# A change to a kernel

A Trainium2 kernel in raw Bass. Each change is traced through the code before it is run; then its result is given, and at the end why.

## The inputs

From the reference program:

~~~python
kernel_name = 'mk_prb_d1_jaxref_r8_e9d5bd'
_drawn_inputs = setup_inputs
def setup_inputs(seed: int=0):
    np.random.seed(seed)
    _w = jnp.asarray
    def _L0_attn_setup():
        import jax, jax.numpy as jnp
        import numpy as np
        EMB, KDIM, B, S = (128, 64, 8, 256)
        key = jax.random.key(seed)
        kx, kq, kk, kv1, kv2 = jax.random.split(key, 5)
        def xavier(k, shape):
            fan_in, fan_out = shape
            lim = (6.0 / (fan_in + fan_out)) ** 0.5
            return jax.random.uniform(k, shape, jnp.float32, -lim, lim)
        return {'x': jax.random.normal(kx, (B, S, EMB), jnp.float32), 'w_q': xavier(kq, (EMB, KDIM)), 'w_k': xavier(kk, (EMB, KDIM)), 'w_v1': xavier(kv1, (EMB, KDIM)), 'w_v2': xavier(kv2, (KDIM, EMB))}
    _L0_attn_in = _L0_attn_setup()
    def _L0_ffn_setup():
        import jax, jax.numpy as jnp
        import numpy as np
        E = 16
        H = 128
        F = 256
        TOP_K = 1
        B, S = (2, 128)
        key = jax.random.key(seed)
        ks = jax.random.split(key, 7)
        s = 0.02
        return {'hidden_states': jax.random.normal(ks[0], (B, S, H), jnp.float32), 'w_router': jax.random.normal(ks[1], (E, H), jnp.float32) * s, 'gate_up_proj': jax.random.normal(ks[2], (E, H, 2 * F), jnp.float32) * s, 'down_proj': jax.random.normal(ks[3], (E, F, H), jnp.float32) * s, 'w_gate': jax.random.normal(ks[4], (F, H), jnp.float32) * s, 'w_up': jax.random.normal(ks[5], (F, H), jnp.float32) * s, 'w_down': jax.random.normal(ks[6], (H, F), jnp.float32) * s}
    _L0_ffn_in = _L0_ffn_setup()
    _d = {'L0_attn_x': _L0_attn_in['x'], 'L0_attn_w_q': _L0_attn_in['w_q'], 'L0_attn_w_k': _L0_attn_in['w_k'], 'L0_attn_w_v1': _L0_attn_in['w_v1'], 'L0_attn_w_v2': _L0_attn_in['w_v2'], 'L0_ffn_w_router': _L0_ffn_in['w_router'], 'L0_ffn_gate_up_proj': _L0_ffn_in['gate_up_proj'], 'L0_ffn_down_proj': _L0_ffn_in['down_proj'], 'L0_ffn_w_gate': _L0_ffn_in['w_gate'], 'L0_ffn_w_up': _L0_ffn_in['w_up'], 'L0_ffn_w_down': _L0_ffn_in['w_down']}
    _x0 = _d['L0_attn_x']
    _d['L0_attn_x'] = jax.random.normal(jax.random.fold_in(jax.random.key(seed), 1), (4, 1024, 128), dtype=_x0.dtype)
    del _x0
    return _d
def setup_inputs(seed=0):
    import zlib
    import numpy as np
    out = dict(_drawn_inputs(seed))
    spreads = {}
    factors = {'L0_ffn_w_router': 8.0,
     'L0_ffn_gate_up_proj': 8.0,
     'L0_ffn_down_proj': 8.0,
     'L0_ffn_w_gate': 6.961,
     'L0_ffn_w_up': 6.905,
     'L0_ffn_w_down': 6.879}
    for name, (base, spread) in spreads.items():
        noise = np.random.default_rng([zlib.crc32(name.encode()), seed]).standard_normal(out[name].shape)
        drawn = base * np.exp(spread * noise) if base else spread * noise
        out[name] = jnp.asarray(drawn.astype(out[name].dtype))
    for name, factor in factors.items():
        out[name] = (out[name] * factor).astype(out[name].dtype)
    return out
~~~

## The kernel

This version passes the check below. Parts that the changes do not touch are left out, as marked.

~~~python
from contextlib import ExitStack
import numpy as np
import concourse.bass as bass
import concourse.mybir as mybir
from concourse.alu_op_type import AluOpType as ALU
ACT = mybir.ActivationFunctionType
AX = mybir.AxisListType
F32 = mybir.dt.float32
F32R = mybir.dt.float32r
BF16 = mybir.dt.bfloat16
I32 = mybir.dt.int32
U32 = mybir.dt.uint32
P = 128
GT = 4
GC = GT * P
EPS = 1e-5
MASKED = -3.0e38
NO_TOKEN = 1 << 20
def build(nc, x, w_small, w_gate_up, w_down, scratch, out):
    B, S, EMB = x.shape
    NT = B * S // P
    NG = NT // GT
    BT = S // P
    BG = BT // GT
    NE, FE = w_down.shape[1], w_down.shape[2]
    KD = 64
    FC = FE // P
    NS = scratch.shape[0] // P
    NP = NS // 2
    ROW = P + 1
    VR = P + NE
    EB = NE // B
# ... lines 33 to 38 left out
    WS = V20 + P
    assert w_small.shape[1] == WS
    STEPS = GT + 2 * GT
    with ExitStack() as ctx:
# ... lines 43 to 59 left out
        rows = sb("rows", [P, NT, ROW])
        qk_all = sb("qk_all", [P, NT * P])
        vr_all = sb("vr_all", [P, NT, VR])
        weh = sb("weh", [P, NE, 2 * FE], F32R)
        we_raw = nc.alloc_sbuf_tensor_at("we_raw", [P, NE, 2 * FE], F32, offset=top[0])
        wel = sb("wel", [P, NE, 2 * FE], F32R)
# ... lines 66 to 69 left out
        before = sb("before", [P, P], BF16)
        onesb = sb("onesb", [P, P], BF16)
        lastf = sb("lastf", [P, NE])
# ... lines 73 to 77 left out
        highest, score = sb("highest", [P, NT]), sb("score", [P, NT])
        onehot = sb("onehot", [P, NT, NE], BF16)
# ... lines 80 to 85 left out
        q_raw = sb("q_raw", [P, S])
        q_hl = sb("q_hl", [P, S], F32R)
        k_raw = sb("k_raw", [P, S])
        k_hi, k_lo = sb("k_hi", [P, S], F32R), sb("k_lo", [P, S], F32R)
        negmax, den, rden = sb("negmax", [P, BT]), sb("den", [P, BT]), sb("rden", [P, BT])
# ... lines 91 to 101 left out
        (xn, xth, xtl, sg, h), (hot_eq, hot_sel, hot_first) = [a[2 * n:2 * n + 2] for n in range(5)], a[10:]
# ... lines 103 to 117 left out
        def psum(name, cols):
            return ctx.enter_context(nc.psum_tensor(name, [P, cols], F32))
# ... lines 120 to 122 left out
        def sem(name, n=None):
            if n is None:
                return ctx.enter_context(nc.semaphore(name))
            return [ctx.enter_context(nc.semaphore(f"{name}{i}")) for i in range(n)]
# ... lines 127 to 132 left out
        ln_step, var_ready, rstd_ready = sem("ln_step"), sem("var_ready"), sem("rstd_ready")
        xn_ready, rows_kept, xt_done = sem("xn_ready", 2), sem("rows_kept", 2), sem("xt_done", 2)
# ... lines 135 to 139 left out
        top_ready, tanh_ready, score_ready = sem("top_ready"), sem("tanh_ready"), sem("score_ready")
        hot_step, onehot_ready = sem("hot_step"), sem("onehot_ready")
        weh_ready, wel_ready = sem("weh_ready"), sem("wel_ready")
# ... lines 143 to 145 left out
        raw_ready, q_hi_ready, q_lo_ready = sem("raw_ready"), sem("q_hi_ready"), sem("q_lo_ready")
        k_hi_ready, k_lo_ready = sem("k_hi_ready"), sem("k_lo_ready")
        s_done, max_ready, exp_done = sem("s_done"), sem("max_ready"), sem("exp_done")
        pt_done, pt_ready, pv_done = sem("pt_done"), sem("pt_ready"), sem("pv_done")
        rden_ready, att_added, out_written = sem("rden_ready", 2), sem("att_added", 2), sem("out_written")
        xe_loaded, ids_kept = sem("xe_loaded", 2), sem("ids_kept")
        xet_done, xeh_ready, xel_ready = sem("xet_done"), sem("xeh_ready"), sem("xel_ready")
        egu_done, esg_ready, eh_ready = sem("egu_done"), sem("esg_ready"), sem("eh_ready")
        eht_done, eht_ready = sem("eht_done"), sem("eht_ready")
        ey_done, y_ready, y_added = sem("ey_done"), sem("y_ready"), sem("y_added", 2)
        primed = [ffn_done, *xt_done, *rows_kept, *h_ready, *shared_added, *vr_kept, *qk_kept, s_done, k_lo_ready,
                  pv_done, pt_done, *rden_ready, exp_done, pt_ready, *att_added]
        out_rows = out.rearrange("b s e -> (b s) e")
        out_tiles = out_rows.rearrange("(t p) e -> p t e", p=P)
        x_tiles = x.rearrange("b (t p) e -> p (b t) e", p=P)
        block = ctx.enter_context(nc.Block())
        def flat(ap):
            return ap.rearrange("p a b -> p (a b)")
        def spread(ap, n):
            return ap[:, :, None].to_broadcast([ap.shape[0], ap.shape[1], n])
        def repeat(ap, n):
            return ap[:, None, :].to_broadcast([ap.shape[0], n, ap.shape[1]])
        def phase_a(eng, step, between=None):
            step(0, True)
            with eng.Fori(1, B - 1) as b:
                step(b, True)
            if between:
                between()
            step(B - 1, False)
        def phase_c(eng, first_half, second_half, routing=None):
            first_half(0, True)
            if routing:
                routing()
            with eng.Fori(1, B) as b:
                second_half(b - 1, b)
                first_half(b, False)
            second_half(B - 1, None)
        def phase_d(eng, step):
            for p in range(4):
                step(p, p % 2)
            with eng.Fori(2, NP // 2 - 1) as i:
                for q in range(2):
                    step(2 * i + q, q, True)
            for p in range(NP - 2, NP + 2):
                step(p, p % 2)
        def live(p, loop):
            return loop or 0 <= p < NP
        @block.sync
        def _(sp):
# ... lines 195 to 209 left out
            def load_raw(col):
                for half in range(2):
                    at_half = slice(half * KD, (half + 1) * KD)
                    sp.dma_start(q_raw[at_half, :], qk_all[0:KD, bass.ds(col, S)]).then_inc(raw_ready, 16)
                    sp.dma_start(k_raw[at_half, :], qk_all[KD:P, bass.ds(col, S)]
                                 ).then_inc(raw_ready, 16)
            def store(t):
                sp.dma_start(out_tiles[:, bass.ds(t, GT), :], res[:, bass.ds(t, GT), :]).then_inc(out_written, 16)
            for u in range(2):
                sp.wait_ge(qk_kept[u], FIRST + 1)
            load_raw(0)
            for u in range(2):
                sp.wait_ge(qk_kept[u], FIRST + B)
            with sp.Fori(1, B) as b:
                col = sp.snap(b * S)
                out_tile = [sp.snap((b - 1) * BT + g * GT) for g in range(BG)]
                sp.wait_ge(k_lo_ready, FIRST + 2 * b)
                load_raw(col)
                for g in range(BG):
                    sp.wait_ge(att_added[g], FIRST + b)
                    store(out_tile[g])
            for g in range(BG):
                sp.wait_ge(att_added[g], FIRST + B)
                store((B - 1) * BT + g * GT)
            sp.wait_ge(row_sent, 16 * NT)
            def load_rows(first_slot, q):
                sp.dma_start(xe[q][:, :, :],
                             scratch[bass.ds(first_slot, 2 * P), :].rearrange("(v p) r -> p v r", p=P)
                             ).then_inc(xe_loaded[q], 16)
            for q in range(2):
                load_rows(q * 2 * P, q)
            with sp.Fori(1, NP // 2) as i:
                first_slot = [sp.snap((2 * i + q) * 2 * P) for q in range(2)]
                used = [sp.snap(2 * i + q - 1) for q in range(2)]
                for q in range(2):
                    sp.wait_ge(xet_done, used[q])
                    sp.wait_ge(ids_kept, used[q])
                    load_rows(first_slot[q], q)
            sp.wait_ge(out_written, 16 * B * BG)
            sp.wait_ge(scratch_blank, 16)
            for q in range(2):
                sp.wait_ge(y_added[q], 16 * NP)
        @block.gpsimd
        def _(pool):
# ... lines 254 to 260 left out
            def rsqrt(b):
                pool.wait_ge(var_ready, b + 1)
                t = bass.ds(b * BT, BT)
                pool.tensor_tensor(ln[7][:, t], ln[6][:, t], minus_half[:, :], ALU.pow).then_inc(rstd_ready, 1)
# ... lines 265 to 281 left out
            pool.affine_select(out=upto[:, :, :], in_=upto[:, :, :], compare_op=ALU.is_ge, fill=0.0, base=0,
                               pattern=[[1, NE], [-1, NE]], channel_multiplier=0).then_inc(const_made, 1)
            pool.iota(lastf[:, :], pattern=[[-1, NE]], base=NE, channel_multiplier=0,
                      allow_small_or_imprecise_dtypes=True).then_inc(const_made, 1)
            pool.iota(slotno[:, :], pattern=[[1, NS]], base=0, channel_multiplier=0,
                      allow_small_or_imprecise_dtypes=True).then_inc(const_made, 1)
            pool.iota(rows[:, :, P].bitcast(I32), pattern=[[P, NT]], base=0, channel_multiplier=1
                      ).then_inc(const_made, 1)
            def step(b, more):
                if more:
                    rsqrt(b + 1)
                for u in range(2):
                    t0 = (2 * b + u) * GT
                    pool.wait_ge(score_ready, 2 * b + u + 1)
                    pool.tensor_tensor(rows[:, bass.ds(t0, GT), 0:P], xn[u][:, :, :],
                                       spread(score[:, bass.ds(t0, GT)], P), ALU.mult
                                       ).then_inc(rows_kept[u], 1)
            phase_a(pool, step)
            step_no = [0]
            def done(ins):
                step_no[0] += 1
                ins.then_inc(rt_step, 1)
                pool.wait_ge(rt_step, step_no[0])
            def sum_to_first(part, n):
                while n > 1:
                    n //= 2
# ... lines 308 to 338 left out
            for u in range(2):
                pool.wait_ge(rows_kept[u], FIRST + B)
            for t in range(NT):
                pool.indirect_dma_start(scratch, bass.IndirectOffsetOnAxis(ap=slot[:, t:t + 1], axis=0),
                                        rows[:, t, :], None).then_inc(row_sent, 16)
            pool.wait_ge(out_written, 16 * B * BG)
            for p in range(-AHEAD, NP):
                if p + AHEAD < NP:
                    load = p + AHEAD
                    pool.wait_ge(xe_loaded[load % 2], 16 * (load // 2 + 1))
                    pool.tensor_copy(ids[:, 2 * load:2 * load + 2], xe[load % 2][:, :, P].bitcast(U32)
                                     ).then_inc(ids_kept, 1)
                if p >= 0:
                    pool.wait_ge(ids_kept, p + 1)
                    pool.wait_ge(y_ready, p + 1)
                    for v in range(2):
# ... lines 355 to 360 left out
        def _(dve):
            mean_e, m2_e, mean_o, m2_o = (stats[:, :, i] for i in (1, 2, 4, 5))
            total, mean, diff, sq, m2, both, var, rstd = ln
            LN_STEPS = BT + 6
            def statistics(b):
                for t in range(BT):
                    dve.bn_stats(flat(stats[:, bass.ds(b * BT + t, 1), :]), flat(res[:, bass.ds(b * BT + t, 1), :])
                                 ).then_inc(ln_step, 1)
                t = bass.ds(b * BT, BT)
                n0 = b * LN_STEPS
                dve.wait_ge(ln_step, n0 + BT)
                dve.tensor_tensor(total[:, t], mean_e[:, t], mean_o[:, t], ALU.add).then_inc(ln_step, 1)
                dve.tensor_tensor(diff[:, t], mean_e[:, t], mean_o[:, t], ALU.subtract).then_inc(ln_step, 1)
                dve.tensor_tensor(m2[:, t], m2_e[:, t], m2_o[:, t], ALU.add).then_inc(ln_step, 1)
                dve.wait_ge(ln_step, n0 + BT + 3)
                dve.tensor_scalar(mean[:, t], total[:, t], 0.5, None, ALU.mult).then_inc(ln_step, 1)
                dve.tensor_tensor(sq[:, t], diff[:, t], diff[:, t], ALU.mult).then_inc(ln_step, 1)
                dve.wait_ge(ln_step, n0 + BT + 5)
                dve.scalar_tensor_tensor(out=both[:, t], in0=sq[:, t], scalar=P / 4, in1=m2[:, t], op0=ALU.mult,
                                         op1=ALU.add).then_inc(ln_step, 1)
                dve.wait_ge(ln_step, n0 + BT + 6)
                dve.tensor_scalar(var[:, t], both[:, t], 1.0 / P, EPS, ALU.mult, ALU.add).then_inc(var_ready, 1)
            def normalize(b, u):
                t0 = (2 * b + u) * GT
                dve.wait_ge(xt_done[u], FIRST + b)
                dve.wait_ge(rows_kept[u], FIRST + b)
                dve.wait_ge(rstd_ready, b + 1)
                for t in range(GT):
                    last = dve.tensor_scalar(xn[u][:, t, :], flat(res[:, bass.ds(t0 + t, 1), :]),
                                             mean[:, bass.ds(t0 + t, 1)], rstd[:, bass.ds(t0 + t, 1)],
                                             ALU.subtract, ALU.mult)
                last.then_inc(xn_ready[u], 1)
            def xt_lo(b, u):
                dve.wait_ge(xth_ready[u], b + 1)
                dve.tensor_tensor(xtl[u][:, :], acc[u][:, :], xth[u][:, :].bitcast(F32), ALU.subtract
                                  ).then_inc(xtl_ready[u], 1)
            def hidden(b, u, c):
                g = 2 * b + u
                dve.wait_ge(sg_ready[c], g + 1)
                dve.wait_ge(ffn_done, FIRST + g)
                dve.tensor_tensor(h[c][:, :], sg[c][:, :], big[c][:, GC:2 * GC], ALU.mult).then_inc(h_ready[c], 1)
            def add_shared(b, u):
                g = 2 * b + u
                dve.wait_ge(ffn_done, FIRST + g + 1)
                r = flat(res[:, bass.ds(g * GT, GT), :])
                dve.tensor_tensor(r, acc[u][:, :], r, ALU.add).then_inc(shared_added[u], 1)
            def top_logit(b, u):
                g = 2 * b + u
                dve.wait_ge(vr_kept[u], FIRST + 2 * b + 2)
                dve.tensor_reduce(highest[:, bass.ds(g * GT, GT)], vr_all[:, bass.ds(g * GT, GT), P:VR], AX.X,
                                  ALU.max).then_inc(top_ready, 1)
            def to_score(b, u):
                s = score[:, bass.ds((2 * b + u) * GT, GT)]
                dve.wait_ge(tanh_ready, 2 * b + u + 1)
                dve.tensor_scalar(s, s, 0.5, 0.5, ALU.mult, ALU.add).then_inc(score_ready, 1)
            def choose(b):
                t = bass.ds(b * BT, BT)
                eq, sel, first = hot_eq[:, :, :], hot_sel[:, :, :], hot_first[:, :]
                dve.wait_ge(top_ready, 2 * b + 2)
                dve.tensor_tensor(eq, vr_all[:, t, P:VR], spread(highest[:, t], NE), ALU.is_equal
                                  ).then_inc(hot_step, 1)
                dve.wait_ge(hot_step, 3 * b + 1)
                dve.tensor_tensor(sel, eq, repeat(lastf[:, :], BT), ALU.mult).then_inc(hot_step, 1)
                dve.wait_ge(hot_step, 3 * b + 2)
                dve.tensor_reduce(first, sel, AX.X, ALU.max).then_inc(hot_step, 1)
                dve.wait_ge(hot_step, 3 * b + 3)
                dve.tensor_tensor(onehot[:, t, :], sel, spread(first, NE), ALU.is_equal).then_inc(onehot_ready, 1)
            def weights_lo(b, k):
                e = EB * b + k
                dve.wait_ge(weh_ready, e + 1)
                dve.tensor_tensor(flat(wel[:, bass.ds(e, 1), :]), flat(we_raw[:, bass.ds(e, 1), :]),
                                  flat(weh[:, bass.ds(e, 1), :]).bitcast(F32), ALU.subtract
                                  ).then_inc(wel_ready, 1)
            dve.wait_ge(x_loaded[0], 16)
            statistics(0)
            dve.wait_ge(ws_loaded, 16)
            dve.tensor_copy(wsh[:, P:DOWN0], ws_raw[:, P:DOWN0]).then_inc(ws_hi, 1)
            for u in range(2):
# ... lines 439 to 446 left out
            dve.wait_ge(x_loaded[1], 16)
            dve.wait_ge(const_made, CONSTS)
            def step(b, more):
                first = isinstance(b, int) and b == 0
                if more:
                    statistics(b + 1)
                if not first:
                    add_shared(b - 1, 1)
                top_logit(b, 0)
                hidden(b, 0, 0)
                to_score(b, 0)
                xt_lo(b, 1)
                hidden(b, 0, 1)
                if more:
                    normalize(b + 1, 0)
                top_logit(b, 1)
                weights_lo(b, 0)
                to_score(b, 1)
                add_shared(b, 0)
                hidden(b, 1, 0)
                weights_lo(b, 1)
                if more:
                    xt_lo(b + 1, 0)
                choose(b)
                weights_lo(b, 2)
                hidden(b, 1, 1)
                if more:
                    normalize(b + 1, 1)
                weights_lo(b, 3)
                if first:
                    for n in range(2, B):
                        dve.wait_ge(x_loaded[n], 16)
            def split_lo(b, half):
                cols = slice(half * S // 2, (half + 1) * S // 2)
                dve.wait_ge(q_hi_ready, 2 * b + half + 1)
                dve.scalar_tensor_tensor(out=q_hl[KD:P, cols], in0=q_raw[KD:P, cols], scalar=float(KD) ** -0.5,
                                         in1=q_hl[KD:P, cols].bitcast(F32), op0=ALU.mult, op1=ALU.subtract
                                         ).then_inc(q_lo_ready, 1)
                dve.wait_ge(k_hi_ready, 2 * b + half + 1)
                dve.tensor_tensor(k_lo[:, cols], k_raw[:, cols], k_hi[:, cols].bitcast(F32),
                                  ALU.subtract).then_inc(k_lo_ready, 1)
            def split_first():
                for half in range(2):
                    split_lo(0, half)
            phase_a(dve, step, split_first)
            add_shared(B - 1, 1)
            def row_max(b, i):
                dve.wait_ge(s_done, FIRST + b * BT + i + 1)
                dve.tensor_reduce(negmax[:, i:i + 1], big[i % 2][:, 0:(i + 1) * P], AX.X, ALU.max,
                                  negate=True).then_inc(max_ready, 1)
            def add_attention(b, g):
                dve.wait_ge(exp_done, FIRST + b * BT + (g + 1) * GT)
                dve.reciprocal(rden[:, g * GT:(g + 1) * GT], den[:, g * GT:(g + 1) * GT]
                               ).then_inc(rden_ready[g], 1)
                dve.wait_ge(rden_ready[g], FIRST + b + 1)
                dve.wait_ge(pv_done, FIRST + b * STEPS + (STEPS if g else GT))
                for t in range(GT):
                    r = flat(res[:, bass.ds(b * BT + g * GT + t, 1), :])
                    last = dve.scalar_tensor_tensor(
                        out=r, in0=acc[g][:, t * P:(t + 1) * P], scalar=rden[:, g * GT + t:g * GT + t + 1],
                        in1=r, op0=ALU.mult, op1=ALU.add)
                last.then_inc(att_added[g], 1)
            def first_half(b, first):
                if first:
                    for i in range(GT + 1):
                        row_max(b, i)
                row_max(b, GT + 1)
                if not first:
                    add_attention(b - 1, 1)
                for i in range(GT + 2, BT):
                    row_max(b, i)
            def second_half(b, following):
                add_attention(b, 0)
                if following is not None:
                    for half in range(2):
                        split_lo(following, half)
                    for i in range(GT + 1):
                        row_max(following, i)
            phase_c(dve, first_half, second_half)
            add_attention(B - 1, 1)
            def step(p, q, loop=False):
                if live(p - 1, loop):
                    dve.wait_ge(eht_done, p)
                    dve.wait_ge(ey_done, max(p - 2, 0) if not loop else p - 2)
                    dve.tensor_copy(eht[1 - q][:, :, :, :].rearrange("p v c t -> p (v c t)"), mid[1][:, :]
                                    ).then_inc(eht_ready, 1)
                if live(p, loop):
                    dve.wait_ge(esg_ready, p + 1)
                    dve.tensor_tensor(eh[q][:, :, :], esg[q][:, :, :],
                                      big[q][:, :].rearrange("p (v f) -> p v f", v=2)[:, :, FE:2 * FE],
                                      ALU.mult).then_inc(eh_ready, 1)
                if live(p + 2, loop):
                    rows_lo(p + 2, q)
# ... lines 540 to 547 left out
        def _(act):
# ... lines 549 to 572 left out
            def step(b, more):
                keep(b, 0)
                score_tanh(b, 0)
                gate(b, 0, 0)
                xt_hi(b, 1)
                gate(b, 0, 1)
                if isinstance(b, int):
                    act.wait_ge(we_loaded[b], 16)
                weights_hi(b, 0)
                keep(b, 1)
                score_tanh(b, 1)
                weights_hi(b, 1)
                gate(b, 1, 0)
                if more:
                    xt_hi(b + 1, 0)
                weights_hi(b, 2)
                gate(b, 1, 1)
                weights_hi(b, 3)
                if isinstance(b, int) and b == 0:
                    for n in range(1, B - 1):
                        act.wait_ge(we_loaded[n], 16)
            def split_hi(b, half):
                cols = slice(half * S // 2, (half + 1) * S // 2)
                act.wait_ge(raw_ready, 64 * b + 64)
                act.wait_ge(s_done, FIRST + b * BT)
                act.mul(q_hl[:, cols], q_raw[:, cols], float(KD) ** -0.5).then_inc(q_hi_ready, 1)
                act.copy(k_hi[:, cols], k_raw[:, cols]).then_inc(k_hi_ready, 1)
            def split_first():
                for half in range(2):
                    split_hi(0, half)
            act.wait_ge(v12_done, 1)
            act.copy(wsh[:, 0:P], mid[1][:, 0:P]).then_inc(v12_hi, 1)
            xt_hi(0, 0)
            phase_a(act, step, split_first)
            def exp(b, i):
                act.wait_ge(max_ready, b * BT + i + 1)
                if not (isinstance(b, int) and b == 0):
                    act.wait_ge(pt_done, FIRST + (b - 1) * STEPS + (i if i < GT else GT + i) + 1)
                act.wait_ge(rden_ready[i // GT], FIRST + b)
                act.activation(prob[i][:, 0:(i + 1) * P], big[i % 2][:, 0:(i + 1) * P], ACT.Exp,
                               bias=negmax[:, i:i + 1], accum_out=den[:, i:i + 1]).then_inc(exp_done, 1)
            def keep_pt(b, n):
                _, c0 = block_of(n)
                act.wait_ge(pt_done, FIRST + b * STEPS + n + 1)
                act.wait_ge(pv_done, FIRST + b * STEPS + max(n - 1, 0))
                act.copy(pt[n % 2][:, c0:GC], mid[n % 2][:, c0:GC]).then_inc(pt_ready, 1)
            def first_half(b, first):
                if first:
                    for u in range(2):
                        act.wait_ge(shared_added[u], FIRST + B)
                        act.wait_ge(rows_kept[u], FIRST + B)
                    for n in range(2):
                        act.wait_ge(ranked, 1)
                        act.copy(flat((rt_ranks, rt_counts)[n][:, :, :]), mid[n][:, 0:NT * NE]
                                 ).then_inc(ranks_kept, 1)
                    for i in range(GT + 1):
                        exp(b, i)
                keep_pt(b, 0)
                for n in range(1, GT):
                    keep_pt(b, n)
                    exp(b, GT + n)
            def second_half(b, following):
                for n in range(GT, STEPS):
                    keep_pt(b, n)
                    if following is not None:
                        if n in (GT, GT + 1):
                            split_hi(following, n - GT)
                        if n > GT + 3:
                            exp(following, n - GT - 4)
                if following is not None:
                    exp(following, GT)
            phase_c(act, first_half, second_half)
            def step(p, q, loop=False):
                if live(p - 2, loop):
                    act.wait_ge(ey_done, p - 1)
                    act.wait_ge(y_added[q], 16 * (p - 2 - q))
                    act.copy(flat(y[q][:, :, :]), acc[q][:, 0:2 * P]).then_inc(y_ready, 1)
                if live(p, loop):
                    act.wait_ge(egu_done, 2 * p + 2)
                    act.wait_ge(eh_ready, max(p - 1, 0) if not loop else p - 1)
                    act.activation(esg[q][:, :, :], big[q][:, :].rearrange("p (v f) -> p v f", v=2)[:, :, 0:FE],
                                   ACT.Silu).then_inc(esg_ready, 1)
                if live(p + 2, loop):
                    rows_hi(p + 2, q)
# ... lines 657 to 663 left out
        def _(pe):
# ... lines 665 to 669 left out
            def small(a0, a1):
                return wsh[:, a0:a1], wsl[:, a0:a1]
# ... lines 672 to 706 left out
            def step(b, more):
                project_x(b, 0)
                if not (isinstance(b, int) and b == 0):
                    down(b - 1, 1)
                gate_up(b, 0, 0)
                transpose_x(b, 1)
                gate_up(b, 0, 1)
                project_x(b, 1)
                down(b, 0)
                gate_up(b, 1, 0)
                if more:
                    transpose_x(b + 1, 0)
                gate_up(b, 1, 1)
# ... lines 720 to 736 left out
            def scores(b, i):
                if i % GT == 0:
                    pe.wait_ge(q_lo_ready, 2 * b + i // GT + 1)
                    pe.wait_ge(k_lo_ready, FIRST + 2 * b + i // GT + 1)
                pe.wait_ge(exp_done, FIRST + b * BT + max(i - 1, 0))
                q = q_hl[:, i * P:(i + 1) * P]
                for k0 in range(0, (i + 1) * P, GC):
                    k1 = min(k0 + GC, (i + 1) * P)
                    dst = big[i % 2][:, k0:k1]
                    pe.matmul(dst, q, k_hi[:, k0:k1], start=True, stop=False)
                    if k1 == (i + 1) * P:
                        pe.matmul(big[i % 2][:, i * P:k1], identb[:, :], causal[:, :], start=False, stop=False)
                    last = pe.matmul(dst, q, k_lo[:, k0:k1], start=False, stop=True)
                last.then_inc(s_done, 1)
            def transposes(b, n):
                kb, c0 = block_of(n)
                g = 0 if n < GT else 1
                pe.wait_ge(exp_done, FIRST + b * BT + (g + 1) * GT)
                pe.wait_ge(pt_ready, FIRST + b * STEPS + max(n - 1, 0))
                for r in range(c0 // P, GT):
                    last = pe.transpose(mid[n % 2][:, r * P:(r + 1) * P],
                                        prob[g * GT + r][:, kb * P:(kb + 1) * P], identf[:, :])
                last.then_inc(pt_done, 1)
            def weigh(b, n):
                kb, c0 = block_of(n)
                g = 0 if n < GT else 1
                if kb == 0:
                    pe.wait_ge(att_added[g], FIRST + b)
                pe.wait_ge(pt_ready, FIRST + b * STEPS + n + 1)
                v = flat(vr_all[:, bass.ds(b * BT + kb, 1), 0:P])
                for r in range(c0 // P, GT):
                    cols = slice(r * P, (r + 1) * P)
                    last = pe.matmul(acc[g][:, cols], pt[n % 2][:, cols], v, start=kb == 0 and r == 0,
                                     stop=True, skip_group_check=True)
                last.then_inc(pv_done, 1)
            def first_half(b, first):
                if first:
                    for i in range(GT + 1):
                        scores(b, i)
                    pe.wait_ge(ranks_kept, 2)
                transposes(b, 0)
                for n in range(GT):
                    if n + 1 < GT:
                        transposes(b, n + 1)
                        scores(b, GT + 1 + n)
                    weigh(b, n)
            def second_half(b, following):
                transposes(b, GT)
                for n in range(GT, STEPS):
                    if n + 1 < STEPS:
                        transposes(b, n + 1)
                    if following is not None and n >= GT + 3:
                        scores(following, n - GT - 3)
                    weigh(b, n)
            phase_c(pe, first_half, second_half)
            def experts(p):
                word = pe.value_load(step_experts[0:1, bass.ds(p, 1)], min_val=0, max_val=(1 << 4 * CODE) - 1)
                e = [pe.snap((word >> n * CODE) & (NE - 1)) for n in range(4)]
                return e[:2], e[2:]
            def transpose_rows(p, q):
                pe.wait_ge(xe_loaded[q], 8 * (p - q) + 16)
                pe.wait_ge(xel_ready, p)
                for v in range(2):
                    last = pe.transpose(mid[0][:, v * P:(v + 1) * P], xe[q][:, v, 0:P], identf[:, :])
                last.then_inc(xet_done, 1)
# ... lines 802 to 817 left out
            def down(p, q, e):
# ... lines 819 to 825 left out
                last.then_inc(ey_done, 1)
            def step(p, q, loop=False):
                e, e_before = experts(p)
                if live(p, loop):
                    gate_up(p, q, 0, e, loop)
                if live(p - 2, loop):
                    down(p - 2, q, e_before)
                if live(p, loop):
                    gate_up(p, q, 1, e, loop)
                if live(p - 1, loop):
                    transpose_hidden(p - 1, 1 - q)
                if live(p + 2, loop):
                    transpose_rows(p + 2, q)
            pe.wait_ge(wel_ready, NE)
            pe.wait_ge(wed_loaded, 16)
            pe.wait_ge(experts_ready, 1)
            pe.wait_ge(att_added[1], FIRST + B)
            for q in range(2):
                transpose_rows(q, q)
            phase_d(pe, step)
CONSTS = 11
ROUND = float(1 << 23)
CODE = 4
AHEAD = 4
FIRST = 1
def block_of(n):
    kb = n if n < GT else n - GT
    return kb, (kb if n < GT else max(kb - GT, 0)) * P
def kernel(L0_attn_x, L0_attn_w_q, L0_attn_w_k, L0_attn_w_v1, L0_attn_w_v2, L0_ffn_w_router,
# ... lines 855 to 858 left out
    F = L0_ffn_w_down.shape[1]
    E = L0_ffn_down_proj.shape[0]
# ... lines 861 to 872 left out
    args = [nc.dram_tensor(n, a.shape, F32, kind="ExternalInput").ap() for n, a in arrays.items()]
    scratch = nc.dram_tensor("scratch", (slot_tiles * P, P + 1), F32, kind="Internal").ap()
    out = nc.dram_tensor("out", x.shape, F32, kind="ExternalOutput").ap()
# ... lines 876 to 878 left out
~~~

## The check

Each version is built for the chip and then run in the instruction-level simulator with its race detector on. The run must end, and the outputs must be finite and agree with the reference within bounds. A version can fail by a data race, a semaphore race, a deadlock, NaN or inf, wrong values, a read of memory that it has not written, or a refusal by the build. The simulator fills memory that was never written with NaN and refuses most reads of bytes that still belong to an earlier tile. The race detector takes semaphore waits and drains, with what follows from them, as order. Queue order serves between TensorE's matmuls and transposes, except in the row-tile case below; on another engine it does not order a compute instruction's write after an earlier compute instruction's read, whatever the distance. It also counts as data races, when nothing orders them, two engines on one PSUM bank and 32-partition quadrant, reads included; two matmuls from different row tiles of one tiling mode into one bank and quadrant; and two Pool instructions in which different Q7 cores both read or both write the same 16 partitions, the cores being counted from each operand's start partition. A wait on an engine's compute instruction covers its earlier compute instructions. Most reads of SBUF or PSUM bytes last written under another tensor's name are refused, padding included.

## Change 1, to the kernel above

~~~diff
--- before.py
+++ after.py
@@ -147,14 +147,14 @@
         k_hi_ready, k_lo_ready = sem("k_hi_ready"), sem("k_lo_ready")
         s_done, max_ready, exp_done = sem("s_done"), sem("max_ready"), sem("exp_done")
         pt_done, pt_ready, pv_done = sem("pt_done"), sem("pt_ready"), sem("pv_done")
-        rden_ready, att_added, out_written = sem("rden_ready", 2), sem("att_added", 2), sem("out_written")
+        rden_ready, att_added, out_written = sem("rden_ready"), sem("att_added", 2), sem("out_written")
         xe_loaded, ids_kept = sem("xe_loaded", 2), sem("ids_kept")
         xet_done, xeh_ready, xel_ready = sem("xet_done"), sem("xeh_ready"), sem("xel_ready")
         egu_done, esg_ready, eh_ready = sem("egu_done"), sem("esg_ready"), sem("eh_ready")
         eht_done, eht_ready = sem("eht_done"), sem("eht_ready")
         ey_done, y_ready, y_added = sem("ey_done"), sem("y_ready"), sem("y_added", 2)
         primed = [ffn_done, *xt_done, *rows_kept, *h_ready, *shared_added, *vr_kept, *qk_kept, s_done, k_lo_ready,
-                  pv_done, pt_done, *rden_ready, exp_done, pt_ready, *att_added]
+                  pv_done, pt_done, rden_ready, exp_done, pt_ready, *att_added]
         out_rows = out.rearrange("b s e -> (b s) e")
         out_tiles = out_rows.rearrange("(t p) e -> p t e", p=P)
         x_tiles = x.rearrange("b (t p) e -> p (b t) e", p=P)
@@ -228,9 +228,6 @@
                 for g in range(BG):
                     sp.wait_ge(att_added[g], FIRST + b)
                     store(out_tile[g])
-            for g in range(BG):
-                sp.wait_ge(att_added[g], FIRST + B)
-                store((B - 1) * BT + g * GT)
             sp.wait_ge(row_sent, 16 * NT)
             def load_rows(first_slot, q):
                 sp.dma_start(xe[q][:, :, :],
@@ -238,6 +235,9 @@
                              ).then_inc(xe_loaded[q], 16)
             for q in range(2):
                 load_rows(q * 2 * P, q)
+            for g in range(BG):
+                sp.wait_ge(att_added[g], FIRST + B)
+                store((B - 1) * BT + g * GT)
             with sp.Fori(1, NP // 2) as i:
                 first_slot = [sp.snap((2 * i + q) * 2 * P) for q in range(2)]
                 used = [sp.snap(2 * i + q - 1) for q in range(2)]
@@ -287,15 +287,25 @@
                       allow_small_or_imprecise_dtypes=True).then_inc(const_made, 1)
             pool.iota(rows[:, :, P].bitcast(I32), pattern=[[P, NT]], base=0, channel_multiplier=1
                       ).then_inc(const_made, 1)
+            def scaled_rows(b, u):
+                t = bass.ds((2 * b + u) * GT, GT)
+                pool.wait_ge(score_ready, 2 * b + u + 1)
+                pool.tensor_tensor(rows[:, t, 0:P], xn[u][:, :, :], spread(score[:, t], P), ALU.mult
+                                   ).then_inc(rows_kept[u], 1)
+            def weights_lo(b, k):
+                e = EB * b + k
+                pool.wait_ge(weh_ready, e + 1)
+                pool.tensor_tensor(flat(wel[:, bass.ds(e, 1), :]), flat(we_raw[:, bass.ds(e, 1), :]),
+                                   flat(weh[:, bass.ds(e, 1), :]).bitcast(F32), ALU.subtract
+                                   ).then_inc(wel_ready, 1)
             def step(b, more):
+                scaled_rows(b, 0)
                 if more:
                     rsqrt(b + 1)
-                for u in range(2):
-                    t0 = (2 * b + u) * GT
-                    pool.wait_ge(score_ready, 2 * b + u + 1)
-                    pool.tensor_tensor(rows[:, bass.ds(t0, GT), 0:P], xn[u][:, :, :],
-                                       spread(score[:, bass.ds(t0, GT)], P), ALU.mult
-                                       ).then_inc(rows_kept[u], 1)
+                weights_lo(b, 0)
+                scaled_rows(b, 1)
+                for k in range(1, EB):
+                    weights_lo(b, k)
             phase_a(pool, step)
             step_no = [0]
             def done(ins):
@@ -341,13 +351,14 @@
             for t in range(NT):
                 pool.indirect_dma_start(scratch, bass.IndirectOffsetOnAxis(ap=slot[:, t:t + 1], axis=0),
                                         rows[:, t, :], None).then_inc(row_sent, 16)
-            pool.wait_ge(out_written, 16 * B * BG)
             for p in range(-AHEAD, NP):
                 if p + AHEAD < NP:
                     load = p + AHEAD
                     pool.wait_ge(xe_loaded[load % 2], 16 * (load // 2 + 1))
                     pool.tensor_copy(ids[:, 2 * load:2 * load + 2], xe[load % 2][:, :, P].bitcast(U32)
                                      ).then_inc(ids_kept, 1)
+                if p == 0:
+                    pool.wait_ge(out_written, 16 * B * BG)
                 if p >= 0:
                     pool.wait_ge(ids_kept, p + 1)
                     pool.wait_ge(y_ready, p + 1)
@@ -366,19 +377,25 @@
                 for t in range(BT):
                     dve.bn_stats(flat(stats[:, bass.ds(b * BT + t, 1), :]), flat(res[:, bass.ds(b * BT + t, 1), :])
                                  ).then_inc(ln_step, 1)
+            def statistics_2(b):
                 t = bass.ds(b * BT, BT)
-                n0 = b * LN_STEPS
-                dve.wait_ge(ln_step, n0 + BT)
+                dve.wait_ge(ln_step, b * LN_STEPS + BT)
                 dve.tensor_tensor(total[:, t], mean_e[:, t], mean_o[:, t], ALU.add).then_inc(ln_step, 1)
                 dve.tensor_tensor(diff[:, t], mean_e[:, t], mean_o[:, t], ALU.subtract).then_inc(ln_step, 1)
                 dve.tensor_tensor(m2[:, t], m2_e[:, t], m2_o[:, t], ALU.add).then_inc(ln_step, 1)
-                dve.wait_ge(ln_step, n0 + BT + 3)
+            def statistics_3(b):
+                t = bass.ds(b * BT, BT)
+                dve.wait_ge(ln_step, b * LN_STEPS + BT + 3)
                 dve.tensor_scalar(mean[:, t], total[:, t], 0.5, None, ALU.mult).then_inc(ln_step, 1)
                 dve.tensor_tensor(sq[:, t], diff[:, t], diff[:, t], ALU.mult).then_inc(ln_step, 1)
-                dve.wait_ge(ln_step, n0 + BT + 5)
+            def statistics_4(b):
+                t = bass.ds(b * BT, BT)
+                dve.wait_ge(ln_step, b * LN_STEPS + BT + 5)
                 dve.scalar_tensor_tensor(out=both[:, t], in0=sq[:, t], scalar=P / 4, in1=m2[:, t], op0=ALU.mult,
                                          op1=ALU.add).then_inc(ln_step, 1)
-                dve.wait_ge(ln_step, n0 + BT + 6)
+            def statistics_5(b):
+                t = bass.ds(b * BT, BT)
+                dve.wait_ge(ln_step, b * LN_STEPS + BT + 6)
                 dve.tensor_scalar(var[:, t], both[:, t], 1.0 / P, EPS, ALU.mult, ALU.add).then_inc(var_ready, 1)
             def normalize(b, u):
                 t0 = (2 * b + u) * GT
@@ -413,26 +430,26 @@
                 s = score[:, bass.ds((2 * b + u) * GT, GT)]
                 dve.wait_ge(tanh_ready, 2 * b + u + 1)
                 dve.tensor_scalar(s, s, 0.5, 0.5, ALU.mult, ALU.add).then_inc(score_ready, 1)
-            def choose(b):
+            def choose(b, part):
                 t = bass.ds(b * BT, BT)
                 eq, sel, first = hot_eq[:, :, :], hot_sel[:, :, :], hot_first[:, :]
-                dve.wait_ge(top_ready, 2 * b + 2)
-                dve.tensor_tensor(eq, vr_all[:, t, P:VR], spread(highest[:, t], NE), ALU.is_equal
-                                  ).then_inc(hot_step, 1)
-                dve.wait_ge(hot_step, 3 * b + 1)
-                dve.tensor_tensor(sel, eq, repeat(lastf[:, :], BT), ALU.mult).then_inc(hot_step, 1)
-                dve.wait_ge(hot_step, 3 * b + 2)
-                dve.tensor_reduce(first, sel, AX.X, ALU.max).then_inc(hot_step, 1)
-                dve.wait_ge(hot_step, 3 * b + 3)
-                dve.tensor_tensor(onehot[:, t, :], sel, spread(first, NE), ALU.is_equal).then_inc(onehot_ready, 1)
-            def weights_lo(b, k):
-                e = EB * b + k
-                dve.wait_ge(weh_ready, e + 1)
-                dve.tensor_tensor(flat(wel[:, bass.ds(e, 1), :]), flat(we_raw[:, bass.ds(e, 1), :]),
-                                  flat(weh[:, bass.ds(e, 1), :]).bitcast(F32), ALU.subtract
-                                  ).then_inc(wel_ready, 1)
+                if part == 0:
+                    dve.wait_ge(top_ready, 2 * b + 2)
+                    dve.tensor_tensor(eq, vr_all[:, t, P:VR], spread(highest[:, t], NE), ALU.is_equal
+                                      ).then_inc(hot_step, 1)
+                if part == 1:
+                    dve.wait_ge(hot_step, 3 * b + 1)
+                    dve.tensor_tensor(sel, eq, repeat(lastf[:, :], BT), ALU.mult).then_inc(hot_step, 1)
+                if part == 2:
+                    dve.wait_ge(hot_step, 3 * b + 2)
+                    dve.tensor_reduce(first, sel, AX.X, ALU.max).then_inc(hot_step, 1)
+                if part == 3:
+                    dve.wait_ge(hot_step, 3 * b + 3)
+                    dve.tensor_tensor(onehot[:, t, :], sel, spread(first, NE), ALU.is_equal
+                                      ).then_inc(onehot_ready, 1)
             dve.wait_ge(x_loaded[0], 16)
-            statistics(0)
+            for part in (statistics, statistics_2, statistics_3, statistics_4, statistics_5):
+                part(0)
             dve.wait_ge(ws_loaded, 16)
             dve.tensor_copy(wsh[:, P:DOWN0], ws_raw[:, P:DOWN0]).then_inc(ws_hi, 1)
             for u in range(2):
@@ -447,33 +464,40 @@
             dve.wait_ge(x_loaded[1], 16)
             dve.wait_ge(const_made, CONSTS)
             def step(b, more):
-                first = isinstance(b, int) and b == 0
-                if more:
-                    statistics(b + 1)
-                if not first:
+                if not (isinstance(b, int) and b == 0):
                     add_shared(b - 1, 1)
                 top_logit(b, 0)
                 hidden(b, 0, 0)
                 to_score(b, 0)
+                if more:
+                    statistics(b + 1)
                 xt_lo(b, 1)
+                if more:
+                    statistics_2(b + 1)
                 hidden(b, 0, 1)
                 if more:
+                    statistics_3(b + 1)
+                    top_logit(b, 1)
+                    statistics_4(b + 1)
+                    to_score(b, 1)
+                    statistics_5(b + 1)
+                else:
+                    top_logit(b, 1)
+                    to_score(b, 1)
+                choose(b, 0)
+                add_shared(b, 0)
+                choose(b, 1)
+                hidden(b, 1, 0)
+                if more:
                     normalize(b + 1, 0)
-                top_logit(b, 1)
-                weights_lo(b, 0)
-                to_score(b, 1)
-                add_shared(b, 0)
-                hidden(b, 1, 0)
-                weights_lo(b, 1)
+                choose(b, 2)
                 if more:
                     xt_lo(b + 1, 0)
-                choose(b)
-                weights_lo(b, 2)
+                choose(b, 3)
                 hidden(b, 1, 1)
                 if more:
                     normalize(b + 1, 1)
-                weights_lo(b, 3)
-                if first:
+                if isinstance(b, int) and b == 0:
                     for n in range(2, B):
                         dve.wait_ge(x_loaded[n], 16)
             def split_lo(b, half):
@@ -494,11 +518,13 @@
                 dve.wait_ge(s_done, FIRST + b * BT + i + 1)
                 dve.tensor_reduce(negmax[:, i:i + 1], big[i % 2][:, 0:(i + 1) * P], AX.X, ALU.max,
                                   negate=True).then_inc(max_ready, 1)
+            def sums(b):
+                dve.wait_ge(exp_done, FIRST + b * BT + BT)
+                for g in range(BG):
+                    dve.wait_ge(att_added[g], FIRST + b)
+                dve.reciprocal(rden[:, :], den[:, :]).then_inc(rden_ready, 1)
             def add_attention(b, g):
-                dve.wait_ge(exp_done, FIRST + b * BT + (g + 1) * GT)
-                dve.reciprocal(rden[:, g * GT:(g + 1) * GT], den[:, g * GT:(g + 1) * GT]
-                               ).then_inc(rden_ready[g], 1)
-                dve.wait_ge(rden_ready[g], FIRST + b + 1)
+                dve.wait_ge(rden_ready, FIRST + b + 1)
                 dve.wait_ge(pv_done, FIRST + b * STEPS + (STEPS if g else GT))
                 for t in range(GT):
                     r = flat(res[:, bass.ds(b * BT + g * GT + t, 1), :])
@@ -508,20 +534,23 @@
                 last.then_inc(att_added[g], 1)
             def first_half(b, first):
                 if first:
-                    for i in range(GT + 1):
+                    for i in range(BT - 2):
                         row_max(b, i)
-                row_max(b, GT + 1)
+                row_max(b, BT - 2)
+                row_max(b, BT - 1)
                 if not first:
                     add_attention(b - 1, 1)
-                for i in range(GT + 2, BT):
-                    row_max(b, i)
             def second_half(b, following):
+                sums(b)
+                if following is None:
+                    add_attention(b, 0)
+                    return
+                split_lo(following, 0)
                 add_attention(b, 0)
-                if following is not None:
-                    for half in range(2):
-                        split_lo(following, half)
-                    for i in range(GT + 1):
-                        row_max(following, i)
+                row_max(following, 0)
+                split_lo(following, 1)
+                for i in range(1, BT - 2):
+                    row_max(following, i)
             phase_c(dve, first_half, second_half)
             add_attention(B - 1, 1)
             def step(p, q, loop=False):
@@ -591,12 +620,14 @@
                 if isinstance(b, int) and b == 0:
                     for n in range(1, B - 1):
                         act.wait_ge(we_loaded[n], 16)
-            def split_hi(b, half):
+            def split_hi(b, half, q_part=True, k_part=True):
                 cols = slice(half * S // 2, (half + 1) * S // 2)
-                act.wait_ge(raw_ready, 64 * b + 64)
-                act.wait_ge(s_done, FIRST + b * BT)
-                act.mul(q_hl[:, cols], q_raw[:, cols], float(KD) ** -0.5).then_inc(q_hi_ready, 1)
-                act.copy(k_hi[:, cols], k_raw[:, cols]).then_inc(k_hi_ready, 1)
+                if q_part:
+                    act.wait_ge(raw_ready, 64 * b + 64)
+                    act.wait_ge(s_done, FIRST + b * BT)
+                    act.mul(q_hl[:, cols], q_raw[:, cols], float(KD) ** -0.5).then_inc(q_hi_ready, 1)
+                if k_part:
+                    act.copy(k_hi[:, cols], k_raw[:, cols]).then_inc(k_hi_ready, 1)
             def split_first():
                 for half in range(2):
                     split_hi(0, half)
@@ -608,7 +639,7 @@
                 act.wait_ge(max_ready, b * BT + i + 1)
                 if not (isinstance(b, int) and b == 0):
                     act.wait_ge(pt_done, FIRST + (b - 1) * STEPS + (i if i < GT else GT + i) + 1)
-                act.wait_ge(rden_ready[i // GT], FIRST + b)
+                act.wait_ge(rden_ready, FIRST + b)
                 act.activation(prob[i][:, 0:(i + 1) * P], big[i % 2][:, 0:(i + 1) * P], ACT.Exp,
                                bias=negmax[:, i:i + 1], accum_out=den[:, i:i + 1]).then_inc(exp_done, 1)
             def keep_pt(b, n):
@@ -625,22 +656,32 @@
                         act.wait_ge(ranked, 1)
                         act.copy(flat((rt_ranks, rt_counts)[n][:, :, :]), mid[n][:, 0:NT * NE]
                                  ).then_inc(ranks_kept, 1)
-                    for i in range(GT + 1):
+                    for i in range(GT):
                         exp(b, i)
-                keep_pt(b, 0)
-                for n in range(1, GT):
+                    keep_pt(b, 0)
+                    for n in range(1, GT):
+                        exp(b, GT + n - 1)
+                        keep_pt(b, n)
+                    exp(b, BT - 1)
+                else:
+                    keep_pt(b, 0)
+                    exp(b, BT - 2)
+                    keep_pt(b, 1)
+                    exp(b, BT - 1)
+                    keep_pt(b, 2)
+                    keep_pt(b, 3)
+            def second_half(b, following):
+                if following is not None:
+                    split_hi(following, 0, k_part=False)
+                keep_pt(b, GT)
+                if following is not None:
+                    split_hi(following, 0, q_part=False)
+                for n in range(GT + 1, STEPS):
                     keep_pt(b, n)
-                    exp(b, GT + n)
-            def second_half(b, following):
-                for n in range(GT, STEPS):
-                    keep_pt(b, n)
-                    if following is not None:
-                        if n in (GT, GT + 1):
-                            split_hi(following, n - GT)
-                        if n > GT + 3:
-                            exp(following, n - GT - 4)
-                if following is not None:
-                    exp(following, GT)
+                    if following is not None and n > GT + 1:
+                        exp(following, n - GT - 2)
+                        if n == GT + 2:
+                            split_hi(following, 1)
             phase_c(act, first_half, second_half)
             def step(p, q, loop=False):
                 if live(p - 2, loop):
@@ -771,22 +812,27 @@
                 last.then_inc(pv_done, 1)
             def first_half(b, first):
                 if first:
-                    for i in range(GT + 1):
+                    for i in range(GT):
                         scores(b, i)
                     pe.wait_ge(ranks_kept, 2)
-                transposes(b, 0)
+                    scores(b, GT)
+                    transposes(b, 0)
+                else:
+                    transposes(b, 0)
+                    scores(b, BT - 1)
                 for n in range(GT):
+                    if first and n + 1 < GT:
+                        scores(b, GT + n + 1)
                     if n + 1 < GT:
                         transposes(b, n + 1)
-                        scores(b, GT + 1 + n)
                     weigh(b, n)
             def second_half(b, following):
                 transposes(b, GT)
                 for n in range(GT, STEPS):
                     if n + 1 < STEPS:
                         transposes(b, n + 1)
-                    if following is not None and n >= GT + 3:
-                        scores(following, n - GT - 3)
+                    if following is not None and n > GT:
+                        scores(following, n - GT - 1)
                     weigh(b, n)
             phase_c(pe, first_half, second_half)
             def experts(p):
@@ -839,9 +885,10 @@
             pe.wait_ge(wel_ready, NE)
             pe.wait_ge(wed_loaded, 16)
             pe.wait_ge(experts_ready, 1)
-            pe.wait_ge(att_added[1], FIRST + B)
             for q in range(2):
                 transpose_rows(q, q)
+            for g in range(2):
+                pe.wait_ge(att_added[g], FIRST + B)
             phase_d(pe, step)
 CONSTS = 11
 ROUND = float(1 << 23)
~~~

### Trace

1. The diff in order.
 - `rden_ready` becomes one semaphore, still in `primed`.
 - SP: the last two stores move below the first two `load_rows`.
 - Pool: `scaled_rows` is split around `rsqrt`, and `weights_lo` arrives from DVE. The `out_written` wait moves to `p == 0`.
 - DVE phase A: `statistics` is cut in five, `choose` in four, and the step is reordered.
 - DVE phase C: `sums` covers all of `den`; `row_max` and `split_lo` are reordered.
 - ACT: `split_hi` gets q and k parts; `exp`/`keep_pt` are reordered.
 - PE: scores 0 to 6 of the next batch run in the second half, score 7 in the first. `transpose_rows` precedes the `att_added` waits.
 Constants: B=4, BT=8, GT=4, STEPS=12, EB=4, NE=16.

2. Can Pool do `weights_lo`? All operands are SBUF, [128,512], starting at partition 0, so PSUM is not involved and each core keeps its own partitions. `we_raw` is placed at `top[0]` immediately before `wel`, so an in-place subtract is possible. Both have the same shape, so each element would be read at the address it is written to. The wait `weh_ready, e + 1` covers ACT's write; ACT's `we_loaded` wait covers the load. For b=0 e is 0..3, for b=3 it is 12..15: 16 increments meet PE's `wait_ge(wel_ready, NE)`. The body of `weights_hi` is left out. Closed.

3. Does the Pool order deadlock phase A? `scaled_rows(b,0)` needs score 2b+1, from DVE's early `to_score(b,0)`. `rsqrt(b+1)` needs `statistics_5(b+1)`, which DVE reaches after `to_score(b,1)` and before any `normalize`. `normalize(b+1,0)` needs `rows_kept[0]` b+2 and `rstd_ready` b+2, both produced before Pool waits for weights. `normalize(b+1,1)` needs `scaled_rows(b,1)`, behind `weights_lo(b,0)`; ACT gives weh before `keep(b,1)`, itself needed by the earlier `top_logit(b,1)`. No cycle in the printed order.

4. Do the statistics pieces keep their counts? Per batch 8+3+2+1=14=`LN_STEPS`; waits stand at 14b+8, +11, +13, +14. Only these pieces increment `ln_step`. Batch 1 is covered by `x_loaded[1]`; batches 2 and 3 by the waits at the end of step 0. Counts agree.

5. Are the `hot_*` buffers safe when interleaved? Part 1 of b overwrites `sel` after `hot_step` 3b+1, an increment later on DVE than the previous part 3, so the wait covers that read. `eq` is rewritten after part 3's wait 3(b-1)+3, which covers its reader. `first` is rewritten after 3b+2. `add_shared(b,0)` remains before the transpose that reuses `acc[0]`. Closed.

6. Is the single `rden_ready` right? `sums(b)` waits for `exp_done` 1+8b+8, so all eight `den` columns are written, and for both `att_added` at 1+b, so the old `rden` has been read. It then raises the count to b+2. `exp(b+1,i)` waits for 1+(b+1), the same b+2, before overwriting `den`. `row_max(b+1,0)` comes after `sums(b)`, so old `negmax` reads are over too. `add_attention(b,g)` waits for b+2. For b=0 priming gives 1. Closed.

7. Is the later k part ordered? `split_hi(f,0,k_part=False)` waits for raw 64f+64 and `s_done` 1+8f on ACT; the k copy follows on ACT and keeps those waits. Scores 0..3 read only columns 0..511, while `split_hi(f,1)` and `split_lo(f,1)` write 512..1023; score 4 waits for half 1 through `i % GT == 0`. SP reloads raw only at `k_lo_ready` 1+2b, both halves of the previous batch.

8. Deadlock in the first half of b=0? PE: s0..s3, s4, t0, s5, t1, w0, s6, t2, w1, s7, t3, w2, w3. ACT: e0..e3, k0, e4, k1, e5, k2, e6, k3, e7. s4 needs e2, s5 e3, s6 e4, s7 e5; t2 needs k0, t3 k1. DVE only does row maxima here. s7 finds e5, which needs s5; progress holds.

9. A middle trip, second half b=1, f=2. PE: t4, t5, w4, t6, s0, w5, t7, s1, w6, t8, s2, w7, t9, s3, w8, t10, s4, w9, t11, s5, w10, s6, w11. ACT: q-hi0, k4, k-hi0, k5, k6, e0, hi1, k7, e1, k8, e2, k9, e3, k10, e4, k11, e5. DVE: sums, lo0, attention 0, max0, lo1, max1..5.
 - s0 needs lo0, which needs k-hi0 after k4 and t4: available.
 - s2 needs e0; s3 e1; s4 e2 and lo1; s5 e3; s6 e4. Each exp stands in ACT's order behind keeps whose transposes PE has already issued.
 - e4 needs `pt_done` through t8, e5 through t9: earlier on PE.
 w4 waits for `att_added[1]`, which DVE produced in the first half after maxima 6 and 7. No cycle.

10. First half b=2: PE t0, s7, t1, w0, then on. ACT k0, e6, k1, e7, k2, k3. s7 needs e5, from the second half; e6 needs s6, already issued; e7 needs s7. Totals are 8 scores, maxima and exps per batch. The last batch returns after `add_attention(b,0)`, and the final call handles group 1. Each `big` buffer is rewritten only after the exp two back, itself after its row max, so no bank conflict arises.

11. Does the early `transpose_rows` collide in `mid[0]`? Its last reader is ACT's `keep_pt(3,10)`. PE's `weigh(3,11)` waited for `pt_ready` of n=11, later on ACT, so that read is complete. The second `transpose_rows` needs `xel_ready` 1 from DVE, behind `add_attention(3,1)`, which needs only `pv_done`, already issued. `acc` is written by phase D only after both `att_added` waits.

12. Are the first loads safe without the final attention wait? `row_sent` 16*32 orders them after every scatter. But if `xe` shared bytes with attention's `prob` or `pt`, batch 3 would still be using them: SP now has only `att_added` 1+3. The placement of `xe` is left out. The printed lines neither show nor exclude sharing, so this stays a risk rather than a finding.

13. Pool's `ids` copies for loads 0..3 run before the `out_written` wait. Loads 2 and 3 need SP's loop, behind stores that need only attention; no Pool wait blocks those. At `p == 0` Pool waits for all 8 stores before the output accumulation that the partly left-out lines issue. Closed.

14. Forecast: no fault follows from the printed orders. The riskiest new access is the early load into `xe`, ordered by `sp.wait_ge(row_sent, 16 * NT)` against the scatter, but its freedom from attention buffers rests on unprinted placement. Were it shared, a data race would come first. A pass is the likelier outcome.

Verdict before the run: it passes the check (chance of passing: 74 in 100).

### Result

The version passed the check.

## Why change 1 passed

A near version failed with a data race:

~~~text
RaceCondition: Single-core race (core 0)
WRITE(rden_92) without proper synchronization with prior op READ(rden_92) which is DVE instruction #189, but this WRITE is only synchronized with DVE instructions through #188.
Prior Instruction I-1594 : DVE TensorScalarPtr out=[dt.float32@res_49_set:R[DVE_tmp_1592][[4096, 128], [1, 128]]] in=[dt.float32@acc1_set:[[512, 128], [1, 128]], dt.float32@rden_92_set+4:[[8, 128], [1, 1]], dt.float32@res_49_set:R[DVE_tmp_1592][[4096, 128], [1, 128]]] op0=AluOpType.mult reverse0=False op1=AluOpType.add reverse1=False apply_transpose=False is_tensor_scalar_addr=False is_scalar_tensor_tensor=True is_tensor_tensor_scan=False negate_second_output=False 
[cut]
~~~

From that version to this one:

~~~diff
--- before.py
+++ after.py
@@ -521,4 +521,6 @@
             def sums(b):
                 dve.wait_ge(exp_done, FIRST + b * BT + BT)
+                for g in range(BG):
+                    dve.wait_ge(att_added[g], FIRST + b)
                 dve.reciprocal(rden[:, :], den[:, :]).then_inc(rden_ready, 1)
             def add_attention(b, g):
~~~

The easiest place to break was `rden`. One `reciprocal` in `sums(b)` now rewrites all eight columns, while `add_attention(b - 1, 1)` stands just ahead of it on DVE and reads columns 4 to 7.

The kept line is `dve.wait_ge(att_added[g], FIRST + b)` for both groups. `last.then_inc(att_added[g], 1)` sits on the last of the four reads, so the wait covers them all. At b=0 the priming to 1 meets it.

The near version had only `dve.wait_ge(exp_done, FIRST + b * BT + BT)`. The eighth exponential waits for `row_max(b, BT - 1)`, so it covers DVE through that maximum, likely #188. `add_attention(b - 1, 1)` follows at once. Its first instruction, reading `acc1` and `rden_92_set+4`, is #189, the read named in the message. The unnamed write is likely the `reciprocal`.

The rule is the check's and the message's: on DVE, queue order does not order a write after an earlier read. The earlier `add_attention(b - 1, 0)` precedes those maxima, so the same wait covers it.

In the kernel before the change, each group's reciprocal wrote its own columns, with later `exp_done` waits between.

On a chip. No chip run of this version is shown, and a pass in the simulator leaves that open.

The trace in hindsight. The forecast was right. Step 6 decided it: it names both `att_added` waits as what protects the old `rden`.

Step 11 is false in "which needs only `pv_done`": `add_attention(3,1)` also waits for `rden_ready` at 5, given by `sums(3)`.

Step 13 is true but incomplete in "`ids` copies for loads 0..3 run before the `out_written` wait": with `AHEAD` 4, trip `p == 0` copies load 4 before that wait, so five loads precede it. Load 4 needs `xet_done` 3, which PE's phase D supplies without the output accumulation.

Step 5's closing line on the transpose and step 11 rest partly on left-out lines. Step 12 left the placement of `xe` open; the pass shows no race there in the simulator.

To carry over. When per-group writes of a small buffer are merged into one write on a non-TensorE engine, check that a wait covers the last read of every group, including a read placed after the instruction that the existing wait reaches.
